# Two-layer cross-attention with top-1 expert routing, shared expert and LoRA feed-forward

A Trainium2 kernel in raw Bass, and a series of changes to it. Each change is traced through the code, then its result is given.

The kernel runs two gated cross-attention layers over 16 batches of 64 tokens, with a routed and shared expert stage between them and a LoRA feed-forward at the end. Five engine programs run side by side: PE does projections, scores, transposes, router logits and ranks into eight PSUM banks, DVE does softmax maxima, statistics and routing, ACT does exponentials, tanh and PSUM copies, Pool does powers, memsets and scatters, and SP and ACT issue loads. Each attention layer is cut into 8 batch pairs and 16 units, and the layer norms into 4 pieces of 2 token tiles. The router works in three groups of tiles, (0, 4), (4, 6) and (6, 8), whose logits and ranks use PSUM banks 0, 5 and 0. All order between engines comes from counted semaphores such as `s_nmr`, `s_zv`, `s_lg`, `s_oh` and `s_pre`; SBUF buffers and PSUM banks are reused by hand.

## The inputs

The reference program's inputs, by name, type and shape:

~~~text
x: float32 [16, 64, 128]
ctx_1024: float32 [16, 64, 128]
fside_1xSxS2_0: float32 [1, 64, 64]
mask_BxS2_bk0: bool [16, 64]
g_xattn: float32 [2]
g_ffn: float32 [2]
L0_xattn_Wq: float32 [128, 128]
L0_xattn_bq: float32 [128]
L0_xattn_Wk: float32 [128, 128]
L0_xattn_bk: float32 [128]
L0_xattn_Wv: float32 [128, 128]
L0_xattn_bv: float32 [128]
L0_xattn_Wo: float32 [128, 128]
L0_xattn_bo: float32 [128]
L0_ffn_gate_w: float32 [8, 128]
L0_ffn_shared_gate: float32 [256, 128]
L0_ffn_shared_up: float32 [256, 128]
L0_ffn_shared_down: float32 [128, 256]
L0_ffn_r_gate: float32 [8, 256, 128]
L0_ffn_r_up: float32 [8, 256, 128]
L0_ffn_r_down: float32 [8, 128, 256]
L1_xattn_in_proj_w: float32 [384, 128]
L1_xattn_in_proj_b: float32 [384]
L1_xattn_out_proj_w: float32 [128, 128]
L1_xattn_out_proj_b: float32 [128]
L1_ffn_wi_w: float32 [512, 128]
L1_ffn_wo_w: float32 [128, 512]
L1_ffn_lora_As: float32 [8, 16, 128]
L1_ffn_lora_Bs: float32 [8, 512, 16]
L1_ffn_top_k_indices: int32 [2]
L1_ffn_top_k_values: float32 [2]
~~~

## The kernel

This version passes the check below. Parts that the changes do not touch are left out, as marked.

~~~python
from contextlib import ExitStack
import concourse.bass as bass
from concourse import mybir
F32 = mybir.dt.float32
BF16 = mybir.dt.bfloat16
U32 = mybir.dt.uint32
I32 = mybir.dt.int32
ALU = mybir.AluOpType
ACT = mybir.ActivationFunctionType
AX = mybir.AxisListType
B, S, D = 16, 64, 128
H, DK = 16, 8
T = B * S
P = 128
TILES = T // P
CH = 2
TPC = TILES // CH
TC = T // CH
PIECES = 4
TPP = TILES // PIECES
PAIRS = B // 2
UNITS = PAIRS * 2
HH = H // 2
HP = H // 2
E, F = 8, 256
SLOT_TILES = TILES + E - 1
ROW_TILES = E * TILES + SLOT_TILES - TILES
GROUPS = [(0, 4), (4, 6), (6, 8)]
ROW = D + 4
F1 = 512
FB1 = F1 // P
RANK, TOPK = 16, 2
SCALE = DK ** -0.5
EPS = 1e-5
NEG = -3.4028234663852886e38
WK, WV, BK, BV, BQ = 0, D, 2 * D, 2 * D + 1, 2 * D + 2
WQ, WO, WGATE = 2 * D + 3, 3 * D + 3, 4 * D + 3
ATT_COLS = 4 * D + 3 + E
ID, ONESX, W8, THR, TRI8, JT = 0, 128, 192, 200, 208, 272
HM = JT + 16
REG, JP = HM + H // 2, HM + H // 2 + E
CONST_COLS = JP + 16
BO0, BO1, GATES, TOPV = 0, D, 2 * D, 2 * D + 4
ROW_COLS = 2 * D + 4 + TOPK
def last_bcast(ap, n):
    return bass.AP(ap.tensor, ap.offset, [list(d) for d in ap.ap] + [[0, n]])
def mid_bcast(ap, n):
    dims = [list(d) for d in ap.ap]
    return bass.AP(ap.tensor, ap.offset, dims[:1] + [[0, n]] + dims[1:])
def build(nc, x_in, ctx_in, att0, att1, consts, constb, rows, shared, rgu, rdn, ffn1, lora, topi,
          bias, mask, tok_ids, empty_in, out):
    with ExitStack() as ctx:
        def sb(name, shape, dt=F32):
            return ctx.enter_context(nc.sbuf_tensor(name, shape, dt))
        def sem(name):
            return ctx.enter_context(nc.semaphore(name))
        bank = [ctx.enter_context(nc.psum_tensor(f"bank{i}", [P, 512], F32)) for i in range(8)]
        xs_dram = nc.dram_tensor("sorted_rows", [ROW_TILES * P, ROW], F32).ap()
        y_dram = nc.dram_tensor("routed_rows", [T, D], F32).ap()
# ... lines 60 to 86 left out
        KT = sb("KT", [P, T])
        QT = sb("QT", [P, 2, T])
# ... lines 89 to 99 left out
        PT = big[:, :].rearrange("p (a t) -> p a t", a=HP)
        hsT = big[:, 0:2 * T].rearrange("p (f t) -> p f t", f=2)
        XS = big[:, 2 * T:2 * T + SLOT_TILES * ROW].rearrange("p (j c) -> p j c", c=ROW)
# ... lines 103 to 138 left out
        onesx = cst[:, ONESX:ONESX + 64].rearrange("p (a c) -> p a c", a=2)
        tri, ones_bf, region = cstb[:, 0:P], cstb[:, P:2 * P], cstb[:, 2 * P:2 * P + E]
        d_att0, d_att1, d_cst, d_row = map(sem, ("d_att0", "d_att1", "d_cst", "d_row"))
        d_ctx, d_x = [sem(f"d_ctx{c}") for c in range(CH)], [sem(f"d_x{c}") for c in range(CH)]
        d_sh, d_rgu, d_rdn, d_f1, d_bm, d_top, d_lora = map(
            sem, ("d_sh", "d_rgu", "d_rdn", "d_f1", "d_bm", "d_top", "d_lora"))
        d_empty, d_tok, d_init, d_kx, d_scat, d_yscat, d_out = map(
            sem, ("d_empty", "d_tok", "d_init", "d_kx", "d_scat", "d_yscat", "d_out"))
        d_yg = [sem(f"d_yg{a}") for a in range(PIECES)]
        d_xs = [sem(f"d_xs{i}") for i in range(SLOT_TILES)]
        s_zq, s_zv, s_nh, s_kx0, s_kx1, s_kxa = map(sem, ("s_zq", "s_zv", "s_nh", "s_kx0", "s_kx1", "s_kxa"))
        v_chain, a_chain, g_chain = sem("v_chain"), sem("a_chain"), sem("g_chain")
        s_tg, s_bvb, s_ob, s_bo, s_xb = map(sem, ("s_tg", "s_bvb", "s_ob", "s_bo", "s_xb"))
        s_kp, s_kt, s_vp, s_ve, s_qp, s_qt = map(sem, ("s_kp", "s_kt", "s_vp", "s_ve", "s_qp", "s_qt"))
        s_ve_, s_pow, s_nmr, s_xnv, s_xna, s_xT, s_xnT = map(
            sem, ("s_var", "s_pow", "s_nmr", "s_xnv", "s_xna", "s_xT", "s_xnT"))
        s_S, s_add, s_mx, s_sub, s_exp, s_T, s_pt, s_av, s_oT, s_op, s_res = map(
            sem, ("s_S", "s_add", "s_mx", "s_sub", "s_exp", "s_T", "s_pt", "s_av", "s_oT", "s_op", "s_res"))
        s_zb = sem("s_zb")
        s_ohs = sem("s_ohs")
        s_score, s_xs0, s_xnp = sem("s_score"), sem("s_xs0"), sem("s_xnp")
        s_lg, s_lmax, s_th, s_oh, s_pre, s_slot, s_te, s_xs = map(
            sem, ("s_lg", "s_lmax", "s_th", "s_oh", "s_pre", "s_slot", "s_te", "s_xs"))
        s_shp, s_sht, s_shh, s_sdn, s_shr = map(sem, ("s_shp", "s_sht", "s_shh", "s_sdn", "s_shr"))
        s_t1, s_xsT, s_gu, s_rt, s_rh, s_t2, s_hT, s_y, s_ys = map(
            sem, ("s_t1", "s_xsT", "s_gu", "s_rt", "s_rh", "s_t2", "s_hT", "s_y", "s_ys"))
        s_wl, s_we, s_z, s_r1, s_h1, s_dn, s_fin = map(
            sem, ("s_wl", "s_we", "s_z", "s_r1", "s_h1", "s_dn", "s_fin"))
        XT_BANK = [(2, 3, 4, 5), (7,) * 4, (2, 3, 6, 7), (7,) * 4]
        K_BANK, V_BANK = [(0, 1), (5, 6)], [(6, 7), (0, 1)]
        Q_BANK = XT_BANK[0::2]
        OB_BANK = (7, 6)
        SH_BANKS = [(1, 2), (3, 4), (1, 2), (6, 7)]
        SD_BANK = (4, 3)
        DN_BANK = (6, 7, 0, 1)
        LG_BANK = (0, 5, 0)
        ACT_HEADS = 3
        RES_X2, RES_L1 = PIECES, 2 * PIECES
        block = ctx.enter_context(nc.Block())
        def tiles(c):
            return slice(c * TPC, (c + 1) * TPC)
        def cols(c, n=TC):
            return slice(c * n, (c + 1) * n)
        def piece(a):
            return slice(a * TPP, (a + 1) * TPP)
        def stat_count(q, a):
            return PIECES * q + a + 1
        def norm_count(q, a):
            return PIECES * q + a + 1 - (2 if (q, a) >= (1, 2) else 0)
        def bank3(i, n):
            return bank[i][:, 0:n * (512 // n)].rearrange("p (a b) -> p a b", a=n)
        @block.sync
        def _(sp):
# ... lines 192 to 203 left out
            sp.dma_start(xs_dram.rearrange("(k p) c -> p k c", p=P),
                         bass.AP(e.tensor, e.offset, [list(e.ap[0]), [0, ROW_TILES], [1, ROW]])).then_inc(d_init, 16)
            sp.dma_start(wat[1][:, :], att1).then_inc(d_att1, 16)
            for r in range(2):
                sp.dma_start(bia[S * r:S * r + S, :], bias).then_inc(d_bm, 16)
# ... lines 209 to 225 left out
            for j in range(SLOT_TILES):
                sp.dma_start(XS[:, j, :], xs_dram[bass.ds(first[j], P), :]).then_inc(d_xs[j], 16)
            sp.wait_ge(s_S, UNITS)
            sp.wait_ge(s_kt, 2 * CH)
            for h in range(H):
                r = slice(h * DK, (h + 1) * DK)
                sp.dma_start(Kx[r, h % HH, :], KT[r, :]).then_inc(d_kx, 16)
            sp.wait_ge(d_yscat, 16 * SLOT_TILES)
            for a in range(PIECES):
# ... lines 235 to 242 left out
        def _(pool):
            links = [0]
            def link(ins):
                links[0] += 1
                ins.then_inc(g_chain, 1)
                pool.wait_ge(g_chain, links[0])
# ... lines 249 to 251 left out
            def rstd_of(q, a):
                pool.wait_ge(s_ve_, stat_count(q, a))
                w = piece(a)
                pool.tensor_tensor(rstd[:, w], ve[:, w], nhalf[:, w], ALU.pow).then_inc(s_pow, 1)
            def residual_base(layer, c):
                pool.wait_ge(s_bo, layer + 1)
                if layer == 0:
                    pool.wait_ge(d_x[c], 16)
                if layer == 1:
                    pool.wait_ge(s_res, RES_X2 + 2 * c + 2)
                pool.tensor_tensor(xb[:, tiles(c), :], xres[2 * layer][:, tiles(c), :],
                                   mid_bcast(bo[:, :], TPC), ALU.add).then_inc(s_xb, 1)
            for c in range(CH):
                pool.memset(Vx[:, c * HH:(c + 1) * HH, :, :], 0.0).then_inc(s_zv, 1)
            for a in (0, 1):
                rstd_of(0, a)
            pool.wait_ge(d_cst, 32)
            for n, w in enumerate((cols(1, TPP * P), cols(1))):
                pool.wait_ge(s_kt, n + 1)
                for h in range(HH):
                    if h == (2, 0)[n]:
                        rstd_of(0, 2 + n)
                    m = cst[:, HM + h:HM + h + 1]
                    pool.tensor_tensor(Kx[:, h, w], KT[:, w],
                                       bass.AP(m.tensor, m.offset, [list(m.ap[0]), [0, w.stop - w.start]]), ALU.mult)\
                        .then_inc(s_kx1, 1)
            for c in range(CH):
                residual_base(0, c)
            for a in (0, 1):
                rstd_of(1, a)
                pool.wait_ge(s_pow, stat_count(1, a))
                for i in range(a * TPP, (a + 1) * TPP):
# ... lines 284 to 287 left out
            def scatter(i):
                pool.indirect_dma_start(out=xs_dram, out_offset=bass.IndirectOffsetOnAxis(ap=slot[:, i:i + 1], axis=0),
                                        in_=xs[:, i, :], in_offset=None).then_inc(d_scat, 16)
            w = slice(*GROUPS[0])
            pool.wait_ge(s_score, 1)
            pool.tensor_tensor(xs[:, w, 0:D], xn[:, w, :], last_bcast(score[:, w], D), ALU.mult).then_inc(s_xs0, 1)
# ... lines 294 to 296 left out
            pool.wait_ge(s_slot, 1)
            for i in range(*GROUPS[0]):
                if i == 2:
                    rstd_of(1, 3)
# ... lines 301 to 306 left out
            for j in range(SLOT_TILES):
                pool.wait_ge(s_ys, j + 1)
                pool.indirect_dma_start(out=y_dram,
                                        out_offset=bass.IndirectOffsetOnAxis(ap=XS.bitcast(U32)[:, j, D:D + 1], axis=0),
                                        in_=ys[:, j, :], in_offset=None,
                                        bounds_check=T - 1, oob_is_err=False).then_inc(d_yscat, 16)
            for a in range(PIECES):
                rstd_of(2, a)
            for u in range(UNITS + 5):
                if u < UNITS:
                    U = UNITS + u
# ... lines 318 to 327 left out
        def _(act):
            act.dma_start(wat[0][:, :], att0).then_inc(d_att0, 16)
            act.dma_start(cst[:, :], consts).then_inc(d_cst, 16)
            act.dma_start(cstb[:, :].bitcast(mybir.dt.uint16), constb).then_inc(d_cst, 16)
            act.wait_ge(s_zb, 1)
            act.activation(tg[:, :], zb[:, 0:4], ACT.Tanh)
            def k_evac(layer, c):
                act.wait_ge(s_kp, CH * layer + c + 1)
                if layer == 1 and c == 0:
                    act.wait_ge(s_kx0, HH - ACT_HEADS)
                    act.wait_ge(s_kx1, 2 * HH)
                act.activation(KT[:, cols(c)], bank[K_BANK[layer][c]][:, :], ACT.Identity,
                               bias=wat[layer][:, BK:BK + 1]).then_inc(s_kt, 1)
            def normalise(q, a):
                act.wait_ge(s_nmr, norm_count(q, a))
                for i in range(a * TPP + (q + 1) % 2, (a + 1) * TPP):
                    ins = act.activation(xn[:, i, :], xres[q][:, i, :], ACT.Identity,
                                         bias=nmr[:, i:i + 1], scale=rstd[:, i:i + 1])
                ins.then_inc(s_xna, 1)
            def xnT_evac(q, a):
                act.wait_ge(s_xT, PIECES * q + a + 1)
                act.activation(xnT[:, cols(a, TPP * P)], bank[XT_BANK[q][a]][:, 0:TPP * P], ACT.Copy).then_inc(s_xnT, 1)
            def shared_tanh(n):
                act.wait_ge(s_shp, n + 1)
                if n >= 2:
                    act.wait_ge(s_shh, n - 1)
                act.activation(tnh[:, n % 2, :], bank[SH_BANKS[n][0]][:, :], ACT.Tanh, scale=0.5).then_inc(s_sht, 1)
            def v_evac(c, r):
                if r == 0:
                    act.wait_ge(s_zv, c + 1)
                    act.wait_ge(s_vp, c + 1)
                src = bank[V_BANK[0][c]][:, :].rearrange("p (b a e d) -> p b a e d", b=HH, a=4, e=2)
                for e in range(2):
                    o = (2 * e + r) * DK
                    ins = act.activation(Vx[S * r:S * r + S, c * HH:(c + 1) * HH, e::2, o:o + DK],
                                         src[S * r:S * r + S, :, :, e, :], ACT.Copy)
                if r == 1:
                    ins.then_inc(s_ve, 1)
            def score_tanh(g):
                w = slice(*GROUPS[g])
                act.wait_ge(s_lmax, g + 1)
                act.activation(th[:, w], lmax[:, w], ACT.Tanh, scale=0.5).then_inc(s_th, 1)
            def relu1(s):
                act.wait_ge(s_z, s + 1)
                if s >= 2:
                    act.wait_ge(s_h1, s - 1)
                act.activation(r1[:, s % 2, :], bank[2 * (s % 3) + 1][:, :], ACT.Relu).then_inc(s_r1, 1)
            def attention(layer):
                for u in range(UNITS + 1):
                    U = UNITS * layer + u
                    if u < UNITS:
                        act.wait_ge(s_sub, U + 1)
                        if U >= 3:
                            act.wait_ge(s_T, U - 2)
                        act.activation(Pe[:, u % 3, :], Sx[:, u % 2, :], ACT.Exp).then_inc(s_exp, 1)
                    if u >= 1:
                        w = u - 1
                        act.wait_ge(s_T, U)
                        act.activation(PT[:, 4 * (w % 2):4 * (w % 2) + 4, cols(w // 2, P)],
                                       bank3(2 + w % 2, 4), ACT.Copy).then_inc(s_pt, 1)
                    q = 2 * layer + 1
                    if u == 1 - layer:
                        normalise(2 * layer, 3)
                    if u == 0 and layer == 0:
                        normalise(0, 2)
                        xnT_evac(0, 2)
                    if u == 2:
                        xnT_evac(2 * layer, 3)
                    if u in (2, 3, 6, 7) and layer == 0:
                        v_evac(u // 4, u % 2)
                    if u == 11 and layer == 1:
                        normalise(q, 0)
                    if u == 14:
                        xnT_evac(q, 0)
                    if u == 15 and layer == 0:
                        xnT_evac(q, 1)
                    if u == 15 and layer == 1:
                        normalise(q, 1)
                if layer == 0:
                    score_tanh(0)
                    normalise(q, 2)
                    xnT_evac(q, 2)
                    shared_tanh(0)
                    score_tanh(1)
                    shared_tanh(1)
                    normalise(q, 3)
                    xnT_evac(q, 3)
                    score_tanh(2)
                    for c in range(CH):
                        k_evac(1, c)
                    shared_tanh(2)
                    shared_tanh(3)
                else:
                    xnT_evac(q, 1)
                    relu1(0)
                    normalise(q, 2)
                    relu1(1)
                    xnT_evac(q, 2)
                    normalise(q, 3)
                    xnT_evac(q, 3)
            act.wait_ge(d_att0, 16)
            k_evac(0, 0)
            normalise(0, 0)
            xnT_evac(0, 0)
            normalise(0, 1)
            act.wait_ge(d_cst, 32)
            act.wait_ge(s_kt, 1)
            w = cols(0, TPP * P)
            for h in range(HH - ACT_HEADS, HH):
                act.activation(Kx[:, h, w], KT[:, w], ACT.Copy, scale=cst[:, HM + h:HM + h + 1]).then_inc(s_kxa, 1)
            xnT_evac(0, 1)
            k_evac(0, 1)
            act.wait_ge(d_row, 16)
            act.activation(tg[:, :], row[:, GATES:GATES + 4], ACT.Tanh).then_inc(s_tg, 1)
            attention(0)
            for j in range(SLOT_TILES + 2):
                if j < SLOT_TILES:
                    act.wait_ge(s_t1, j + 1)
                    if j >= 2:
                        act.wait_ge(s_gu, j - 1)
                    act.activation(xsT[:, j % 2, :], bank[j % 2][:, 0:P], ACT.Copy).then_inc(s_xsT, 1)
                if 1 <= j <= SLOT_TILES:
                    w = j - 1
                    act.wait_ge(s_gu, w + 1)
# ... lines 452 to 461 left out
            for a in (0, 1):
                normalise(2, a)
                xnT_evac(2, a)
            normalise(2, 2)
            xnT_evac(2, 2)
            attention(1)
            for s in range(2, CH * FB1):
                relu1(s)
        @block.vector
        def _(dve):
            links = [0]
            def link(ins):
                links[0] += 1
                ins.then_inc(v_chain, 1)
                dve.wait_ge(v_chain, links[0])
            def stats(q, a):
                w = range(a * TPP, (a + 1) * TPP)
                for i in w:
                    ins = dve.bn_stats(st[:, i, :], xres[q][:, i, :])
                link(ins)
                for i in w:
                    ins = dve.bn_aggr(mv[:, i, :], st[:, i, :])
                link(ins)
                w = slice(w[0], w[-1] + 1)
                dve.tensor_scalar(ve[:, w], mv[:, w, 1], EPS, None, ALU.add).then_inc(s_ve_, 1)
            def mean_rstd(q, a):
                dve.wait_ge(s_pow, stat_count(q, a))
                w = piece(a)
                dve.scalar_tensor_tensor(out=nmr[:, w], in0=mv[:, w, 0], scalar=-1.0,
                                         in1=rstd[:, w], op0=ALU.mult, op1=ALU.mult).then_inc(s_nmr, 1)
            def normalise(q, a):
                mean_rstd(q, a)
                i = a * TPP
                dve.tensor_scalar(xn[:, i, :], xres[q][:, i, :], mv[:, i, 0:1], rstd[:, i:i + 1],
                                  ALU.subtract, ALU.mult).then_inc(s_xnv, 1)
            def bias_cols(layer):
                dve.tensor_scalar(bvb[:, :], ident, 0.0, wat[layer][:, BV:BV + 1], ALU.mult, ALU.add).then_inc(s_bvb, 1)
            def bias_out(layer):
                dve.wait_ge(s_ob, layer + 1)
                link(dve.tensor_tensor(bo[:, :], bank[OB_BANK[layer]][:, 0:D], row[:, (BO0, BO1)[layer]:(BO0, BO1)[layer] + D],
                                       ALU.add))
                dve.tensor_scalar(bo[:, :], bo[:, :], tg[:, layer:layer + 1], None, ALU.mult).then_inc(s_bo, 1)
            def v_evac(c):
                dve.wait_ge(s_vp, CH + c + 1)
                src = bank[V_BANK[1][c]][:, :].rearrange("p (b a e d) -> p b a e d", b=HH, a=4, e=2)
                for r in range(2):
                    for e in range(2):
                        o = (2 * e + r) * DK
                        ins = dve.tensor_copy(
                            Vx[S * r:S * r + S, c * HH:(c + 1) * HH, e::2, o:o + DK], src[S * r:S * r + S, :, :, e, :])
                ins.then_inc(s_ve, 1)
            def q_evac(layer, a):
                dve.wait_ge(s_qp, PIECES * layer + a + 1)
                for hh in range(2):
                    w = slice(hh * P // 2, (hh + 1) * P // 2)
                    dve.tensor_scalar(QT[w, hh, cols(a, TPP * P)], bank[Q_BANK[layer][a]][w, 0:TPP * P],
                                      wat[layer][w, BQ:BQ + 1], SCALE, ALU.add, ALU.mult).then_inc(s_qt, 1)
            def unit(layer, u):
                U = UNITS * layer + u
                ps = bank3(u % 2, HH)
                dve.wait_ge(s_S, U + 1)
                if layer == 0:
                    link(dve.tensor_reduce(mx[:, u % 4, :], ps, AX.X, ALU.max))
                    if u >= 2:
                        dve.wait_ge(s_exp, U - 1)
                    dve.tensor_tensor(Sx[:, u % 2, :].rearrange("p (h k) -> p h k", h=HH), ps,
                                      last_bcast(mx[:, u % 4, :], S), ALU.subtract).then_inc(s_sub, 1)
                else:
                    sa = Sa[:, u % 2, :].rearrange("p (h k) -> p h k", h=HH)
                    if u >= 2:
                        dve.wait_ge(s_sub, U - 1)
                    dve.tensor_tensor(sa, ps, mid_bcast(bm[:, u // 2, :], HH), ALU.add).then_inc(s_add, 1)
                    dve.wait_ge(s_add, u + 1)
                    dve.tensor_reduce(mx[:, u % 4, :], sa, AX.X, ALU.max).then_inc(s_mx, 1)
            def norm(layer, bp):
                dve.wait_ge(s_av, PAIRS * layer + bp + 1)
                link(dve.reciprocal(oT[:, cols(bp, P)], bank[4 + bp % 2][:, P:2 * P]))
                dve.tensor_tensor(oT[:, cols(bp, P)], bank[4 + bp % 2][:, 0:P], oT[:, cols(bp, P)], ALU.mult)\
                    .then_inc(s_oT, 1)
            def add_out(layer, a):
                dve.wait_ge(s_op, PAIRS * layer + TPP * (a + 1))
                dve.wait_ge(s_xb, CH * layer + a // 2 + 1)
                dve.scalar_tensor_tensor(out=xres[2 * layer + 1][:, piece(a), :],
                                         in0=bank[6][:, 0:TPP * D].rearrange("p (i d) -> p i d", i=TPP),
                                         scalar=tg[:, layer:layer + 1], in1=xb[:, piece(a), :],
                                         op0=ALU.mult, op1=ALU.add).then_inc(s_res, 1)
            def residual(layer, a):
                add_out(layer, a)
                dve.wait_ge(s_res, (0, RES_L1)[layer] + a + 1)
                stats(2 * layer + 1, a)
            def pick(g):
                t0, t1 = GROUPS[g]
                w, n = slice(t0, t1), t1 - t0
                lg = bank[LG_BANK[g]][:, 0:n * E].rearrange("p (i e) -> p i e", e=E)
                dve.wait_ge(s_lg, g + 1)
                dve.tensor_reduce(lmax[:, w], lg, AX.X, ALU.max).then_inc(s_lmax, 1)
                dve.wait_ge(s_lmax, g + 1)
                link(dve.tensor_tensor(eq[:, w, :], lg, last_bcast(lmax[:, w], E), ALU.is_equal))
                link(dve.tensor_tensor(wv[:, w, :], eq[:, w, :], mid_bcast(cst[:, W8:W8 + E], n), ALU.mult))
                link(dve.tensor_reduce(fmx[:, w], wv[:, w, :], AX.X, ALU.max))
                dve.tensor_tensor(oh[:, w, :], wv[:, w, :], last_bcast(fmx[:, w], E), ALU.is_equal).then_inc(s_oh, 1)
                dve.wait_ge(s_th, g + 1)
                dve.tensor_scalar(score[:, w], th[:, w], 0.5, 0.5, ALU.mult, ALU.add).then_inc(s_score, 1)
            def scale_rows(g):
                w = slice(*GROUPS[g])
                dve.wait_ge(s_score, g + 1)
                dve.tensor_tensor(xs[:, w, 0:D], xn[:, w, :], last_bcast(score[:, w], D), ALU.mult).then_inc(s_xs, 1)
            def place(g):
                t0, t1 = GROUPS[g]
                w, n = slice(t0, t1), t1 - t0
                pre = bank[LG_BANK[g]][:, 64:64 + n * E].rearrange("p (i e) -> p i e", e=E)
                dve.wait_ge(s_pre, g + 1)
                link(dve.tensor_tensor(slo[:, w, :], pre, oh[:, w, :], ALU.mult))
                with nc.allow_low_precision(reason="one whole number and zeros"):
                    dve.tensor_reduce(slot[:, w], slo[:, w, :], AX.X, ALU.add).then_inc(s_slot, 1)
            def sum_groups(g):
                w = slice(0, GROUPS[g][0])
                dve.wait_ge(s_oh, g)
                with nc.allow_low_precision(reason="counts up to 8"):
                    dve.tensor_reduce(ohs[:, g, :], oh[:, w, :].rearrange("p i e -> p e i"), AX.X, ALU.add)\
                        .then_inc(s_ohs, 1)
            def tile_table():
                cnt = bank[LG_BANK[-1]][0:1, 128:128 + E]
                link(dve.tensor_tensor(cmp8[0:1, :, :], last_bcast(cnt, 8), mid_bcast(cst[0:1, THR:THR + 8], E), ALU.is_gt))
                link(dve.tensor_reduce(nt[0:1, :], cmp8[0:1, :, :], AX.X, ALU.add))
                link(dve.tensor_tensor(nt8[0:1, :, :], mid_bcast(nt[0:1, :], E),
                                       cst[0:1, TRI8:TRI8 + 64].rearrange("p (a b) -> p a b", a=E), ALU.mult))
                link(dve.tensor_reduce(endt[0:1, :], nt8[0:1, :, :], AX.X, ALU.add))
                link(dve.tensor_tensor(tej[:, :, :], mid_bcast(endt[0:1, :], SLOT_TILES),
                                       last_bcast(cst[0:1, JT:JT + SLOT_TILES], E), ALU.is_le))
                link(dve.tensor_reduce(tef[:, :], tej[:, :, :], AX.X, ALU.add))
                link(dve.tensor_tensor(tbj[:, :, :], tej[:, :, :], mid_bcast(nt[0:1, :], SLOT_TILES), ALU.mult))
                link(dve.tensor_reduce(tbf[:, :], tbj[:, :, :], AX.X, ALU.add))
                link(dve.tensor_scalar(teo[:, :], tef[:, :], float(E - 1), float(2 * D), ALU.min, ALU.mult))
                link(dve.scalar_tensor_tensor(out=row0f[:, :], in0=tbf[:, :], scalar=-float(P),
                                              in1=cst[0:1, JP:JP + SLOT_TILES], op0=ALU.mult, op1=ALU.add))
                dve.scalar_tensor_tensor(out=row0[:, :], in0=tef[:, :], scalar=float(T),
                                         in1=row0f[:, :], op0=ALU.mult, op1=ALU.add).then_inc(s_te, 1)
            def attention(layer, step):
                q = 2 * layer + 1
                for bp in range(PAIRS):
                    unit(layer, 2 * bp)
                    if bp == 0 and layer == 0:
                        normalise(0, 2)
                        stats(0, 3)
                    if bp == 0 and layer == 1:
                        normalise(2, 3)
                    if bp in (1, 2):
                        q_evac(layer, bp + 1)
                    if bp in (5, 7) and layer == 1:
                        mean_rstd(q, (bp - 5) // 2)
                    unit(layer, 2 * bp + 1)
                    if bp == 0:
                        q_evac(layer, 1)
                        if layer == 0:
                            normalise(0, 3)
                            dve.wait_ge(s_tg, 1)
                            dve.wait_ge(d_row, 16)
                            bias_out(0)
                    if bp >= 2:
                        norm(layer, bp - 2)
                    if bp in (4, 6):
                        residual(layer, (bp - 4) // 2)
                if layer == 0:
                    residual(0, 2)
                    pick(0)
                    mean_rstd(q, 2)
                    norm(0, 6)
                    sum_groups(1)
                    place(0)
                    norm(0, 7)
                    residual(0, 3)
                    pick(1)
                    sum_groups(2)
                    mean_rstd(q, 3)
                    place(1)
                    scale_rows(1)
                    step(0)
                    pick(2)
                    scale_rows(2)
                    place(2)
                    tile_table()
                    for n in range(1, 4):
                        step(n)
                else:
                    norm(1, 6)
                    residual(1, 2)
                    norm(1, 7)
                    mean_rstd(q, 2)
                    step(0)
                    residual(1, 3)
                    mean_rstd(q, 3)
                    step(1)
            def shared_step(n):
                c, f = n // 2, n % 2
                g, up = SH_BANKS[n]
                dve.wait_ge(s_sht, n + 1)
                link(dve.scalar_tensor_tensor(out=gac[:, n % 2, :], in0=tnh[:, n % 2, :], scalar=1.0,
                                              in1=bank[g][:, :], op0=ALU.add, op1=ALU.mult))
                dve.scalar_tensor_tensor(out=hsT[:, f, cols(c)], in0=gac[:, n % 2, :], scalar=0.5,
                                         in1=bank[up][:, :], op0=ALU.mult, op1=ALU.mult).then_inc(s_shh, 1)
            def ffn1_step(s):
                c, f = s // FB1, s % FB1
                dve.wait_ge(s_z, s + 1)
                link(dve.tensor_scalar(r0[:, s % 2, :], bank[2 * (s % 3)][:, :], 0.0, row[:, TOPV:TOPV + 1],
                                       ALU.max, ALU.mult))
                dve.wait_ge(s_r1, s + 1)
                dve.scalar_tensor_tensor(out=h1T[:, f, cols(c)], in0=r1[:, s % 2, :], scalar=row[:, TOPV + 1:TOPV + 2],
                                         in1=r0[:, s % 2, :], op0=ALU.mult, op1=ALU.add).then_inc(s_h1, 1)
# ... lines 671 to 674 left out
            for a in (0, 1):
                normalise(0, a)
            dve.wait_ge(d_cst, 32)
            dve.wait_ge(s_kt, 1)
            w = cols(0, TPP * P)
            for h in range(HH - ACT_HEADS):
                dve.tensor_scalar(Kx[:, h, w], KT[:, w], cst[:, HM + h:HM + h + 1], None, ALU.mult).then_inc(s_kx0, 1)
            dve.wait_ge(s_zq, 1)
            dve.wait_ge(d_att0, 16)
            bias_cols(0)
            q_evac(0, 0)
            dve.wait_ge(d_x[1], 16)
            stats(0, 2)
            attention(0, shared_step)
            def shared_out(c):
                dve.wait_ge(s_sdn, c + 1)
                dve.scalar_tensor_tensor(out=xb[:, tiles(c), :], in0=bank3(SD_BANK[c], TPC), scalar=tg[:, 2:3],
                                         in1=xres[1][:, tiles(c), :], op0=ALU.mult, op1=ALU.add).then_inc(s_shr, 1)
            def bias_mask():
                dve.wait_ge(d_att1, 16)
                bias_cols(1)
                dve.wait_ge(d_bm, 64)
                link(dve.tensor_scalar(bm[:, :, :], msk[:, :, :], NEG, None, ALU.mult))
                link(dve.tensor_tensor(bm[:, :, :], bm[:, :, :], mid_bcast(bia[:, :], PAIRS), ALU.add))
            shared_out(0)
            for j in range(SLOT_TILES + 2):
# ... lines 701 to 744 left out
        def _(pe):
            def mm(o, l, r, first=True, last=True, **k):
                return pe.matmul(o, l, r, start=first, stop=last, **k)
            def keep_warm(b, n):
                for _ in range(n):
                    mm(bank[b][0:32, :].rearrange("p (a c) -> p a c", c=32), zb[:, :], mid_bcast(zb[:, :], TC // 32))
            def k_proj(layer, chunks=range(CH)):
                for c in chunks:
                    if layer == 0:
                        pe.wait_ge(d_ctx[c], 16)
                    elif c == 0:
                        pe.wait_ge(d_att1, 16)
                        pe.wait_ge(s_slot, 2)
                    else:
                        pe.wait_ge(s_res, PIECES)
                    mm(bank[K_BANK[layer][c]][:, :], wat[layer][:, WK:WK + D], ctxT[:, cols(c)]).then_inc(s_kp, 1)
            def v_proj(layer, c):
                wvt = wat[layer][:, WV:WV + D].rearrange("p (a r d) -> p r a d", r=2, d=DK)
                for n in range(HH):
                    b = c * HH + n
                    for r in range(2):
                        o = bank[V_BANK[layer][c]][S * r:S * r + S, n * S:(n + 1) * S]
                        ins = mm(o.rearrange("p (a d) -> p a d", d=DK), ctxT[:, b * S:(b + 1) * S], wvt[:, r])
                ins.then_inc(s_vp, 1)
            def out_bias(layer):
                if layer == 1:
                    pe.wait_ge(s_ys, SLOT_TILES)
                pe.wait_ge(s_bvb, layer + 1)
                mm(bank[OB_BANK[layer]][:, 0:D], bvb[:, :], wat[layer][:, WO:WO + D]).then_inc(s_ob, 1)
            def xn_transpose(q, a):
                n = PIECES * q + a + 1
# ... lines 776 to 787 left out
            def q_proj(layer, a):
                pe.wait_ge(s_xnT, PIECES * 2 * layer + a + 1)
                mm(bank[Q_BANK[layer][a]][:, 0:TPP * P], wat[layer][:, WQ:WQ + D], xnT[:, cols(a, TPP * P)])\
                    .then_inc(s_qp, 1)
            def scores(layer, u):
                U = UNITS * layer + u
# ... lines 794 to 804 left out
            def transposes(layer, u):
                U = UNITS * layer + u
                if u == 1:
                    pe.wait_ge(s_qt, 2 * (PIECES * layer + 2))
                pe.wait_ge(s_exp, U + 1)
                if U >= 2:
                    pe.wait_ge(s_pt, U - 1)
                for m in range(4):
                    ins = pe.transpose(bank[2 + u % 2][:, m * P:(m + 1) * P], Pe[:, u % 3, m * P:(m + 1) * P], ident)
                ins.then_inc(s_T, 1)
            def values(layer, bp):
                pe.wait_ge(s_pt, UNITS * layer + 2 * bp + 2)
                pe.wait_ge(s_ve, CH * layer + bp // (PAIRS // CH) + 1)
                if layer == 0 and bp < 2:
                    pe.wait_ge(s_qt, 2 * (3 + bp))
# ... lines 820 to 835 left out
            def out_proj(layer, bp):
                pe.wait_ge(s_oT, PAIRS * layer + bp + 1)
                if layer == 1 and bp == 0:
                    pe.wait_ge(s_qt, 2 * (PIECES + 3))
                if bp % TPP == 0 and bp:
                    pe.wait_ge(s_res, (0, RES_L1)[layer] + bp // TPP)
                k = bp % TPP
                mm(bank[6][:, k * D:(k + 1) * D], oT[:, bp * P:(bp + 1) * P], wat[layer][:, WO:WO + D]).then_inc(s_op, 1)
            def attention(layer, step):
                q = 2 * layer + 1
                if layer == 1:
                    pe.wait_ge(d_kx, 16 * H)
                    pe.wait_ge(s_ve, 2 * CH)
                for bp in range(PAIRS + 1):
                    if bp == 2:
# ... lines 851 to 856 left out
                    if layer == 0:
                        if bp == 0:
                            pe.wait_ge(s_kx0, HH - ACT_HEADS)
                            pe.wait_ge(s_kxa, ACT_HEADS)
                            pe.wait_ge(s_kt, CH)
                        if bp == 2:
                            pe.wait_ge(s_kx1, HH)
                        if bp == 4:
                            pe.wait_ge(s_kx1, 2 * HH)
                    for hh in range(2):
                        if bp < PAIRS:
# ... lines 868 to 933 left out
            def shared_up(n, halves=(0, 1)):
# ... lines 935 to 944 left out
                if n == 3:
                    pe.wait_ge(s_kt, 2 * CH)
                pe.wait_ge(s_xnT, PIECES + 2 * c + 2)
                for k in halves:
# ... lines 949 to 951 left out
            def ffn1_up(s):
# ... lines 953 to 963 left out
                for k in range(TOPK):
                    ins = mm(bank[2 * (s % 3) + k][:, :], weff[:, k, f * P:(f + 1) * P], xnT[:, cols(c)])
                ins.then_inc(s_z, 1)
            def logits(g):
                t0, t1 = GROUPS[g]
                if g == 0:
                    pe.wait_ge(s_sub, UNITS)
                if g == 1:
                    pe.wait_ge(s_oT, PAIRS)
                if g == 2:
                    pe.wait_ge(s_slot, 1)
                n = t1 - t0
                pre = bank[LG_BANK[g]][:, 64:64 + n * E].rearrange("p (i e) -> p i e", e=E)
                mm(pre, ones_bf, mid_bcast(region, n), skip_group_check=True)
                if g:
                    pe.wait_ge(s_ohs, g)
                    mm(pre, ones_bf, mid_bcast(ohs[:, g, :], n), first=False, skip_group_check=True)
                if g == len(GROUPS) - 1:
                    mm(bank[LG_BANK[g]][:, 128:128 + E], ones_bf, ohs[:, g, :], first=False, skip_group_check=True)
                pe.wait_ge(s_xnT, PIECES + t1 // TPP)
                for i in range(t0, t1):
                    ins = mm(bank[LG_BANK[g]][:, (i - t0) * E:(i - t0 + 1) * E], xnT[:, i * P:(i + 1) * P],
                             wat[0][:, WGATE:WGATE + E], first=False, skip_group_check=True)
                ins.then_inc(s_lg, 1)
            def ranks(g):
                t0, t1 = GROUPS[g]
                n = t1 - t0
                flat = lambda ap: ap.rearrange("p i e -> p (i e)")
                pre = bank[LG_BANK[g]][:, 64:64 + n * E]
                cnt = bank[LG_BANK[g]][:, 128:128 + E]
                pe.wait_ge(s_oh, g + 1)
                ins = mm(pre, tri, flat(oh[:, t0:t1, :]), first=False, skip_group_check=True)
                for s in range(1, n):
                    ins = mm(pre[:, s * E:n * E], ones_bf, flat(oh[:, t0:t1 - s, :]), first=False, skip_group_check=True)
                if g == len(GROUPS) - 1:
                    for i in range(t0, t1):
                        ins = mm(cnt, ones_bf, oh[:, i, :], first=False, skip_group_check=True)
                ins.then_inc(s_pre, 1)
            def shared_down(c):
                pe.wait_ge(s_shh, (2, 4)[c])
                for i in range(TPC):
                    t = c * TPC + i
                    for f in range(2):
                        ins = mm(bank[SD_BANK[c]][:, i * D:(i + 1) * D], hsT[:, f, t * P:(t + 1) * P],
                                 wsh[:, 2 * F + f * D:2 * F + (f + 1) * D], first=(f == 0), last=(f == 1))
                ins.then_inc(s_sdn, 1)
            attention(0, shared_up)
            pe.wait_ge(d_rgu, 16)
            pe.wait_ge(d_rdn, 16)
            pe.wait_ge(s_te, 1)
            pe.wait_ge(s_kt, 2 * CH)
            _, first_col = nc.values_load_multi_w_load_instructions(
                teo[0:1, 0:SLOT_TILES], engines=[mybir.EngineType.PE], min_val=0, max_val=(E - 1) * 2 * D,
                skip_runtime_bounds_check_because="the table clamps these values")
            keep_warm(0, 14)
            for j in range(SLOT_TILES + 3):
# ... lines 1020 to 1024 left out
                if 1 <= j <= SLOT_TILES:
                    w = j - 1
                    e = first_col[w]
                    pe.wait_ge(s_xsT, w + 1)
                    mm(bank[2 + w % 2][:, :], xsT[:, w % 2, :], wgu[:, bass.ds(e * 2, 2 * F)]).then_inc(s_gu, 1)
                if 2 <= j <= SLOT_TILES + 1:
                    w = j - 2
# ... lines 1032 to 1056 left out
            for k in range(TOPK):
                r = slice(32 * k, 32 * k + RANK)
                mm(bank[4 + k][:, :], lor[r, 0:D], lor[r, D:D + F1]).then_inc(s_wl, 1)
            pe.wait_ge(s_bo, 2)
            keep_warm(6, 16)
# ... lines 1062 to 1080 left out
_ORDER = ["x_in", "ctx_in", "att0", "att1", "consts", "constb", "rows", "shared", "rgu", "rdn", "ffn1", "lora",
# ... lines 1082 to 1084 left out
    def col(v):
        return v.reshape(-1, 1)
# ... lines 1087 to 1136 left out
def kernel(**inputs):
# ... lines 1138 to 1144 left out
    for name in _ORDER:
        a = _np.ascontiguousarray(packed[name])
        arrays[name] = a
        args.append(nc.dram_tensor(name, a.shape, _mybir.dt.from_np(a.dtype), kind="ExternalInput").ap())
    out = nc.dram_tensor("out", (T, D), F32, kind="ExternalOutput").ap()
# ... lines 1150 to 1153 left out
~~~

## The check

Each version is built for the chip and then run in the instruction-level simulator with its race detector on. The run must end, and the outputs must be finite and agree with the reference within bounds. A version can fail by a data race (a PSUM bank conflict among them), a semaphore race, a deadlock, NaN or inf, wrong values, a read of memory that it has not written, or a refusal by the build. The simulator fills memory that was never written with NaN and refuses most reads of bytes that still belong to an earlier tile.

## Change 1, to the kernel above

~~~diff
--- before.py
+++ after.py
@@ -155,7 +155,7 @@
         s_S, s_add, s_mx, s_sub, s_exp, s_T, s_pt, s_av, s_oT, s_op, s_res = map(
             sem, ("s_S", "s_add", "s_mx", "s_sub", "s_exp", "s_T", "s_pt", "s_av", "s_oT", "s_op", "s_res"))
         s_zb = sem("s_zb")
-        s_ohs = sem("s_ohs")
+        s_ohs, s_cnt = sem("s_ohs"), sem("s_cnt")
         s_score, s_xs0, s_xnp = sem("s_score"), sem("s_xs0"), sem("s_xnp")
         s_lg, s_lmax, s_th, s_oh, s_pre, s_slot, s_te, s_xs = map(
             sem, ("s_lg", "s_lmax", "s_th", "s_oh", "s_pre", "s_slot", "s_te", "s_xs"))
@@ -261,8 +261,7 @@
                     pool.wait_ge(s_res, RES_X2 + 2 * c + 2)
                 pool.tensor_tensor(xb[:, tiles(c), :], xres[2 * layer][:, tiles(c), :],
                                    mid_bcast(bo[:, :], TPC), ALU.add).then_inc(s_xb, 1)
-            for c in range(CH):
-                pool.memset(Vx[:, c * HH:(c + 1) * HH, :, :], 0.0).then_inc(s_zv, 1)
+            pool.memset(Vx[:, 0:HH, :, :], 0.0).then_inc(s_zv, 1)
             for a in (0, 1):
                 rstd_of(0, a)
             pool.wait_ge(d_cst, 32)
@@ -271,6 +270,8 @@
                 for h in range(HH):
                     if h == (2, 0)[n]:
                         rstd_of(0, 2 + n)
+                    if n == 1 and h == HH // 2:
+                        pool.memset(Vx[:, HH:B, :, :], 0.0).then_inc(s_zv, 1)
                     m = cst[:, HM + h:HM + h + 1]
                     pool.tensor_tensor(Kx[:, h, w], KT[:, w],
                                        bass.AP(m.tensor, m.offset, [list(m.ap[0]), [0, w.stop - w.start]]), ALU.mult)\
@@ -389,7 +390,6 @@
                     if u == 1 - layer:
                         normalise(2 * layer, 3)
                     if u == 0 and layer == 0:
-                        normalise(0, 2)
                         xnT_evac(0, 2)
                     if u == 2:
                         xnT_evac(2 * layer, 3)
@@ -427,9 +427,9 @@
                     xnT_evac(q, 3)
             act.wait_ge(d_att0, 16)
             k_evac(0, 0)
-            normalise(0, 0)
+            for a in (0, 1):
+                normalise(0, a)
             xnT_evac(0, 0)
-            normalise(0, 1)
             act.wait_ge(d_cst, 32)
             act.wait_ge(s_kt, 1)
             w = cols(0, TPP * P)
@@ -439,6 +439,7 @@
             k_evac(0, 1)
             act.wait_ge(d_row, 16)
             act.activation(tg[:, :], row[:, GATES:GATES + 4], ACT.Tanh).then_inc(s_tg, 1)
+            normalise(0, 2)
             attention(0)
             for j in range(SLOT_TILES + 2):
                 if j < SLOT_TILES:
@@ -582,6 +583,7 @@
                         .then_inc(s_ohs, 1)
             def tile_table():
                 cnt = bank[LG_BANK[-1]][0:1, 128:128 + E]
+                dve.wait_ge(s_cnt, 1)
                 link(dve.tensor_tensor(cmp8[0:1, :, :], last_bcast(cnt, 8), mid_bcast(cst[0:1, THR:THR + 8], E), ALU.is_gt))
                 link(dve.tensor_reduce(nt[0:1, :], cmp8[0:1, :, :], AX.X, ALU.add))
                 link(dve.tensor_tensor(nt8[0:1, :, :], mid_bcast(nt[0:1, :], E),
@@ -602,7 +604,6 @@
                 for bp in range(PAIRS):
                     unit(layer, 2 * bp)
                     if bp == 0 and layer == 0:
-                        normalise(0, 2)
                         stats(0, 3)
                     if bp == 0 and layer == 1:
                         normalise(2, 3)
@@ -632,10 +633,10 @@
                     norm(0, 7)
                     residual(0, 3)
                     pick(1)
-                    sum_groups(2)
                     mean_rstd(q, 3)
                     place(1)
                     scale_rows(1)
+                    sum_groups(2)
                     step(0)
                     pick(2)
                     scale_rows(2)
@@ -685,6 +686,7 @@
             q_evac(0, 0)
             dve.wait_ge(d_x[1], 16)
             stats(0, 2)
+            normalise(0, 2)
             attention(0, shared_step)
             def shared_out(c):
                 dve.wait_ge(s_sdn, c + 1)
@@ -972,18 +974,10 @@
                     pe.wait_ge(s_oT, PAIRS)
                 if g == 2:
                     pe.wait_ge(s_slot, 1)
-                n = t1 - t0
-                pre = bank[LG_BANK[g]][:, 64:64 + n * E].rearrange("p (i e) -> p i e", e=E)
-                mm(pre, ones_bf, mid_bcast(region, n), skip_group_check=True)
-                if g:
-                    pe.wait_ge(s_ohs, g)
-                    mm(pre, ones_bf, mid_bcast(ohs[:, g, :], n), first=False, skip_group_check=True)
-                if g == len(GROUPS) - 1:
-                    mm(bank[LG_BANK[g]][:, 128:128 + E], ones_bf, ohs[:, g, :], first=False, skip_group_check=True)
                 pe.wait_ge(s_xnT, PIECES + t1 // TPP)
                 for i in range(t0, t1):
                     ins = mm(bank[LG_BANK[g]][:, (i - t0) * E:(i - t0 + 1) * E], xnT[:, i * P:(i + 1) * P],
-                             wat[0][:, WGATE:WGATE + E], first=False, skip_group_check=True)
+                             wat[0][:, WGATE:WGATE + E])
                 ins.then_inc(s_lg, 1)
             def ranks(g):
                 t0, t1 = GROUPS[g]
@@ -991,14 +985,21 @@
                 flat = lambda ap: ap.rearrange("p i e -> p (i e)")
                 pre = bank[LG_BANK[g]][:, 64:64 + n * E]
                 cnt = bank[LG_BANK[g]][:, 128:128 + E]
+                mm(pre.rearrange("p (i e) -> p i e", e=E), ones_bf, mid_bcast(region, n), skip_group_check=True)
+                if g:
+                    pe.wait_ge(s_ohs, g)
+                    mm(pre.rearrange("p (i e) -> p i e", e=E), ones_bf, mid_bcast(ohs[:, g, :], n),
+                       first=False, skip_group_check=True)
                 pe.wait_ge(s_oh, g + 1)
                 ins = mm(pre, tri, flat(oh[:, t0:t1, :]), first=False, skip_group_check=True)
                 for s in range(1, n):
                     ins = mm(pre[:, s * E:n * E], ones_bf, flat(oh[:, t0:t1 - s, :]), first=False, skip_group_check=True)
+                ins.then_inc(s_pre, 1)
                 if g == len(GROUPS) - 1:
+                    mm(cnt, ones_bf, ohs[:, g, :], last=False)
                     for i in range(t0, t1):
-                        ins = mm(cnt, ones_bf, oh[:, i, :], first=False, skip_group_check=True)
-                ins.then_inc(s_pre, 1)
+                        ins = mm(cnt, ones_bf, oh[:, i, :], first=False, last=(i == t1 - 1))
+                    ins.then_inc(s_cnt, 1)
             def shared_down(c):
                 pe.wait_ge(s_shh, (2, 4)[c])
                 for i in range(TPC):
~~~

The change moves the Vx memset for batches 8–15, normalise(0, 2) and sum_groups(2), shifts the pre and cnt seeding matmuls from logits into ranks, and signals cnt through s_cnt. Two things are to be checked: whether DVE's reads of lg and pre are kept apart from PE writes to the same bank, and whether each start flag in LG_BANK leaves the lg, pre and cnt sums intact.

`pick(0)` waits for `s_lg` at 1; its `tensor_reduce` and `is_equal` then read `lg`, columns 0 to 31 of bank 0. After the diff `logits(0)` ends at `ins.then_inc(s_lg, 1)`, and the seed `mm(pre.rearrange("p (i e) -> p i e", e=E), ones_bf, mid_bcast(region, n), skip_group_check=True)` opens `ranks(0)`, writing columns 64 to 95 of bank 0 on all partitions. `pe.wait_ge(s_oh, g + 1)`, which puts PE behind `pick`, stands below the seed. No printed wait therefore orders the seed behind the reduction. The Trainium skill's PSUM page says that such accesses collide even on disjoint columns.

A start flag clears a bank's written bits on the 32-partition quadrants that its matmul writes and keeps the data. Each `lg` tile is one matmul, `pre` adds onto its seed, and `cnt` starts after the last `pre` matmul, so the sums hold.

A second fault is in `ranks(2)`: `s_pre` rises before the `cnt` matmuls, which write bank 0 while `place(2)` reads `pre` there. Group 0 comes before group 2, so the seed against `pick(0)` is met first, a race on bank 0.

Verdict: it fails with a data race.

Result: the version failed with a data race.

~~~text
PsumBankConflict: PSUM bank conflict (core 0): DVE READ(bank0) and the earlier PE WRITE(bank0) both use PSUM bank 0, partitions 0-31, and nothing orders them: the earlier instruction is PE instruction #335 and engine DVE is only synchronized with PE instructions through #310. Two engines may not access one 2048-byte PSUM bank within the same 32-partition quadrant at the same time, reads included and whether or not their bytes overlap (here partitions 0-127 on PE and 0-127 on DVE): the bank is one single-ported RAM per partition and the hardware does not arbitrate. On trn2 the NEFF runs to completion and NRT reports TRAINIUM_NC_ERROR_TYPE_PSUM_COLLISION (NRT_EXEC_COMPLETED_WITH_ERR, code 1004), a colliding read can return corrupted data and a colliding Activation or DVE write is mostly dropped; measured for every pairing of a PE write, an Activation read or write and a DVE read or write in one block, clean across quadrants and across banks. Order the two with a semaphore wait, or put them on different banks. (neuron-cc's scheduler fences such pairs, in a pass concourse does not run; Tile serializes the accesses to each PSUM bank.)
[cut]
~~~

## Change 2, to the kernel above

~~~diff
--- before.py
+++ after.py
@@ -155,7 +155,7 @@
         s_S, s_add, s_mx, s_sub, s_exp, s_T, s_pt, s_av, s_oT, s_op, s_res = map(
             sem, ("s_S", "s_add", "s_mx", "s_sub", "s_exp", "s_T", "s_pt", "s_av", "s_oT", "s_op", "s_res"))
         s_zb = sem("s_zb")
-        s_ohs = sem("s_ohs")
+        s_ohs, s_cnt = sem("s_ohs"), sem("s_cnt")
         s_score, s_xs0, s_xnp = sem("s_score"), sem("s_xs0"), sem("s_xnp")
         s_lg, s_lmax, s_th, s_oh, s_pre, s_slot, s_te, s_xs = map(
             sem, ("s_lg", "s_lmax", "s_th", "s_oh", "s_pre", "s_slot", "s_te", "s_xs"))
@@ -261,8 +261,7 @@
                     pool.wait_ge(s_res, RES_X2 + 2 * c + 2)
                 pool.tensor_tensor(xb[:, tiles(c), :], xres[2 * layer][:, tiles(c), :],
                                    mid_bcast(bo[:, :], TPC), ALU.add).then_inc(s_xb, 1)
-            for c in range(CH):
-                pool.memset(Vx[:, c * HH:(c + 1) * HH, :, :], 0.0).then_inc(s_zv, 1)
+            pool.memset(Vx[:, 0:HH, :, :], 0.0).then_inc(s_zv, 1)
             for a in (0, 1):
                 rstd_of(0, a)
             pool.wait_ge(d_cst, 32)
@@ -271,6 +270,8 @@
                 for h in range(HH):
                     if h == (2, 0)[n]:
                         rstd_of(0, 2 + n)
+                    if n == 1 and h == HH // 2:
+                        pool.memset(Vx[:, HH:B, :, :], 0.0).then_inc(s_zv, 1)
                     m = cst[:, HM + h:HM + h + 1]
                     pool.tensor_tensor(Kx[:, h, w], KT[:, w],
                                        bass.AP(m.tensor, m.offset, [list(m.ap[0]), [0, w.stop - w.start]]), ALU.mult)\
@@ -389,7 +390,6 @@
                     if u == 1 - layer:
                         normalise(2 * layer, 3)
                     if u == 0 and layer == 0:
-                        normalise(0, 2)
                         xnT_evac(0, 2)
                     if u == 2:
                         xnT_evac(2 * layer, 3)
@@ -427,9 +427,9 @@
                     xnT_evac(q, 3)
             act.wait_ge(d_att0, 16)
             k_evac(0, 0)
-            normalise(0, 0)
+            for a in (0, 1):
+                normalise(0, a)
             xnT_evac(0, 0)
-            normalise(0, 1)
             act.wait_ge(d_cst, 32)
             act.wait_ge(s_kt, 1)
             w = cols(0, TPP * P)
@@ -439,6 +439,7 @@
             k_evac(0, 1)
             act.wait_ge(d_row, 16)
             act.activation(tg[:, :], row[:, GATES:GATES + 4], ACT.Tanh).then_inc(s_tg, 1)
+            normalise(0, 2)
             attention(0)
             for j in range(SLOT_TILES + 2):
                 if j < SLOT_TILES:
@@ -582,6 +583,7 @@
                         .then_inc(s_ohs, 1)
             def tile_table():
                 cnt = bank[LG_BANK[-1]][0:1, 128:128 + E]
+                dve.wait_ge(s_cnt, 1)
                 link(dve.tensor_tensor(cmp8[0:1, :, :], last_bcast(cnt, 8), mid_bcast(cst[0:1, THR:THR + 8], E), ALU.is_gt))
                 link(dve.tensor_reduce(nt[0:1, :], cmp8[0:1, :, :], AX.X, ALU.add))
                 link(dve.tensor_tensor(nt8[0:1, :, :], mid_bcast(nt[0:1, :], E),
@@ -602,7 +604,6 @@
                 for bp in range(PAIRS):
                     unit(layer, 2 * bp)
                     if bp == 0 and layer == 0:
-                        normalise(0, 2)
                         stats(0, 3)
                     if bp == 0 and layer == 1:
                         normalise(2, 3)
@@ -685,6 +686,7 @@
             q_evac(0, 0)
             dve.wait_ge(d_x[1], 16)
             stats(0, 2)
+            normalise(0, 2)
             attention(0, shared_step)
             def shared_out(c):
                 dve.wait_ge(s_sdn, c + 1)
@@ -995,10 +997,11 @@
                 ins = mm(pre, tri, flat(oh[:, t0:t1, :]), first=False, skip_group_check=True)
                 for s in range(1, n):
                     ins = mm(pre[:, s * E:n * E], ones_bf, flat(oh[:, t0:t1 - s, :]), first=False, skip_group_check=True)
+                ins.then_inc(s_pre, 1)
                 if g == len(GROUPS) - 1:
                     for i in range(t0, t1):
                         ins = mm(cnt, ones_bf, oh[:, i, :], first=False, skip_group_check=True)
-                ins.then_inc(s_pre, 1)
+                    ins.then_inc(s_cnt, 1)
             def shared_down(c):
                 pe.wait_ge(s_shh, (2, 4)[c])
                 for i in range(TPC):
~~~

The change moves the second Vx memset into Pool's Kx loop, hoists normalise(0, 2) on ACT and DVE, and has ranks signal s_pre before the cnt matmuls, which get their own semaphore s_cnt. Two things are to be checked: whether place(2) reads pre apart from the cnt matmuls' writes to the same bank, and whether v_evac(1, 0) writes Vx only after its memset.

`LG_BANK[2]` is 0, so for group 2 `pre` is columns 64 to 79 of bank 0 and `cnt` is columns 128 to 135 of the same bank, both on 128 partitions. `ranks(2)` now attaches `ins.then_inc(s_pre, 1)` to the last `pre` matmul and then issues two more matmuls into `cnt`, for tiles 6 and 7. DVE's `place(2)` waits only for `s_pre` at 3 and then reads `pre`. `dve.wait_ge(s_cnt, 1)` stands in `tile_table`, which DVE runs after `place(2)`.

MATMULs finish in order, so `s_pre` at 3 covers what precedes it and nothing behind it. The `cnt` writes and the read of `pre` share a bank and its quadrants with no wait between them, which is a collision whatever the columns.

For `Vx` there are two memsets: `0:HH` brings `s_zv` to 1 and `HH:B` brings it to 2. `v_evac(1, 0)` waits for `c + 1`, which is 2, so both are complete before ACT writes batches 8 to 15. That place holds; the read in `place(2)` races with PE on bank 0.

Verdict: it fails with a data race.

Result: the version failed with a data race.

~~~text
PsumBankConflict: PSUM bank conflict (core 0): DVE READ(bank0) and the earlier PE WRITE(bank0) both use PSUM bank 0, partitions 0-31, and nothing orders them: the earlier instruction is PE instruction #392 and engine DVE is only synchronized with PE instructions through #390. Two engines may not access one 2048-byte PSUM bank within the same 32-partition quadrant at the same time, reads included and whether or not their bytes overlap (here partitions 0-127 on PE and 0-127 on DVE): the bank is one single-ported RAM per partition and the hardware does not arbitrate. On trn2 the NEFF runs to completion and NRT reports TRAINIUM_NC_ERROR_TYPE_PSUM_COLLISION (NRT_EXEC_COMPLETED_WITH_ERR, code 1004), a colliding read can return corrupted data and a colliding Activation or DVE write is mostly dropped; measured for every pairing of a PE write, an Activation read or write and a DVE read or write in one block, clean across quadrants and across banks. Order the two with a semaphore wait, or put them on different banks. (neuron-cc's scheduler fences such pairs, in a pass concourse does not run; Tile serializes the accesses to each PSUM bank.)
[cut]
~~~

## Change 3, to the kernel above

~~~diff
--- before.py
+++ after.py
@@ -389,7 +389,6 @@
                     if u == 1 - layer:
                         normalise(2 * layer, 3)
                     if u == 0 and layer == 0:
-                        normalise(0, 2)
                         xnT_evac(0, 2)
                     if u == 2:
                         xnT_evac(2 * layer, 3)
@@ -427,9 +426,9 @@
                     xnT_evac(q, 3)
             act.wait_ge(d_att0, 16)
             k_evac(0, 0)
-            normalise(0, 0)
+            for a in (0, 1):
+                normalise(0, a)
             xnT_evac(0, 0)
-            normalise(0, 1)
             act.wait_ge(d_cst, 32)
             act.wait_ge(s_kt, 1)
             w = cols(0, TPP * P)
@@ -439,6 +438,7 @@
             k_evac(0, 1)
             act.wait_ge(d_row, 16)
             act.activation(tg[:, :], row[:, GATES:GATES + 4], ACT.Tanh).then_inc(s_tg, 1)
+            normalise(0, 2)
             attention(0)
             for j in range(SLOT_TILES + 2):
                 if j < SLOT_TILES:
~~~

The change reorders ACT's prologue so that normalise(0, 1) precedes xnT_evac(0, 0), and moves normalise(0, 2) from unit 0 of attention(0) to just before it. Two things are to be checked: whether DVE can raise s_nmr to 3 without waiting for ACT's first Exp, and whether s_nmr can reach 2 before ACT runs xnT_evac(0, 0).

DVE raises `s_nmr` to 3 in `normalise(0, 2)`, after `unit(0, 0)`. With u = 0 that unit waits for `s_S` at 1 and not for `s_exp`. In the kernel above ACT's first Exp waited for `s_sub` at 1 before its own `normalise(0, 2)`, so the scores and this unit never needed that normalise. The work ACT issues before `attention(0)` still includes all it did before. `mean_rstd(0, 2)` needs `s_pow` at 3, which Pool raises at n = 0, h = 2 from `stats(0, 2)` and `s_kt` at 1. No Exp is in this chain.

On DVE `normalise(0, 0)` and `normalise(0, 1)` are adjacent, and the second adds only a wait for `s_pow` at 2. Pool runs `rstd_of(0, 1)` directly after `rstd_of(0, 0)`, waiting only for DVE's `s_ve_`. Whatever DVE runs ahead of them also precedes `s_nmr` at 1, which ACT awaits before `xnT_evac(0, 0)` in either order. So 2 arrives without that copy.

`s_xna` still counts pieces 0, 1, 2 in order, so its consumers see the same data.

Verdict: it passes the check.

Result: the version passed the check.

## Change 4, to the kernel above

~~~diff
--- before.py
+++ after.py
@@ -389,7 +389,6 @@
                     if u == 1 - layer:
                         normalise(2 * layer, 3)
                     if u == 0 and layer == 0:
-                        normalise(0, 2)
                         xnT_evac(0, 2)
                     if u == 2:
                         xnT_evac(2 * layer, 3)
@@ -439,6 +438,7 @@
             k_evac(0, 1)
             act.wait_ge(d_row, 16)
             act.activation(tg[:, :], row[:, GATES:GATES + 4], ACT.Tanh).then_inc(s_tg, 1)
+            normalise(0, 2)
             attention(0)
             for j in range(SLOT_TILES + 2):
                 if j < SLOT_TILES:
~~~

The change moves ACT's normalise(0, 2) from unit 0 of attention(0), after the first Exp, to just before attention(0), leaving DVE's order as it was. Two things are to be checked: whether DVE can finish unit(0, 0) and raise s_nmr to 3 while ACT waits ahead of its first Exp, and whether that wait covers the xres, nmr and rstd data ACT then reads.

DVE's first step in `attention(0, shared_step)` is `unit(0, 0)`, which waits for `s_S` at 1; its `if u >= 2` guard skips the `s_exp` wait. Next comes `normalise(0, 2)`, whose `mean_rstd` needs `s_pow` at 3. Pool raises that at n = 0, h = 2, from `stats(0, 2)` and `s_kt` at 1, both of which precede this point on DVE and ACT. In the kernel above ACT's first Exp awaited `s_sub` at 1 from this unit before its `normalise(0, 2)`, so `s_S` at 1 needs only ACT's earlier lines, which still come first. `s_nmr` reaches 3 with no Exp issued.

`norm_count(0, 2)` is 3, and ACT handles only tile 5, because its range starts at 2 * 2 + 1. The third increment is on the DVE instruction that writes `nmr` for tiles 4 and 5. That instruction follows the `s_pow` wait for the same piece of `rstd` and `dve.wait_ge(d_x[1], 16)` for the `xres` rows. ACT's wait inherits all three orders.

`s_xna` still rises in piece order, and `xnT_evac(0, 2)` remains behind the first Exp.

Verdict: it passes the check.

Result: the version passed the check.
